# A change to a kernel

A Trainium2 kernel in Tile for eight cores. Each change is traced through the code before it is run; then its result is given, and at the end why.

## The inputs

From the reference program:

~~~python
kernel_name = 'mk_sandwich_d2_jaxref_r4_734202'
~~~

The reference program's inputs, by name, type and shape, before any split over the cores:

~~~text
L0_attn_x: bfloat16 [4, 1024, 256]
L0_attn_Wq: bfloat16 [256, 256]
L0_attn_Wk: bfloat16 [256, 256]
L0_attn_Wv: bfloat16 [256, 256]
L0_ffn_theta: bfloat16 [256, 256]
L0_ffn_phi: bfloat16 [256, 256]
L0_ffn_theta_noise: bfloat16 [256, 256]
L0_ffn_phi_noise: bfloat16 [256, 256]
L1_attn_w_qkv: bfloat16 [3, 16, 16, 256]
L1_attn_w_o: bfloat16 [256, 256]
L1_ffn_w1_w: bfloat16 [1024, 256]
L1_ffn_w1_s: bfloat16 [1024]
L1_ffn_w2_w: bfloat16 [1024, 256]
L1_ffn_w2_s: bfloat16 [1024]
L1_ffn_h1_w: bfloat16 [1024, 1024]
L1_ffn_h1_s: bfloat16 [1024]
L1_ffn_h2_w: bfloat16 [1024, 1024]
L1_ffn_h2_s: bfloat16 [1024]
L1_ffn_w3_w: bfloat16 [256, 1024]
L1_ffn_w3_s: bfloat16 [256]
~~~

## The kernel

This version passes the check below.

~~~python
import math
from contextlib import nullcontext
import ml_dtypes
import numpy as np
import concourse.bass as bass
import concourse.tile as tile
from concourse import mybir
BF = mybir.dt.bfloat16
F32 = mybir.dt.float32
ACT = mybir.ActivationFunctionType
ALU = mybir.AluOpType
AX = mybir.AxisListType
GROUPS = [list(range(8))]
SAFE = 0.92
LAG = 3
EPS = 1e-5
ALL8 = ("core_a", "core_b", "hbm")
def input_shard_spec():
    return {
        "L0_attn_x": (("core_a", "core_b"), None, None),
        "L1_ffn_w1_w": (ALL8, None),
        "L1_ffn_w2_w": (ALL8, None),
        "L1_ffn_h1_w": (ALL8, None),
        "L1_ffn_h2_w": (ALL8, None),
        "L1_ffn_w3_w": (None, ALL8),
        "L1_ffn_w1_s": (ALL8,),
        "L1_ffn_w2_s": (ALL8,),
        "L1_ffn_h1_s": (ALL8,),
        "L1_ffn_h2_s": (ALL8,),
    }
def const_table():
    t = np.zeros((2, 128, 192), np.float32)
    i = np.arange(128)
    q = np.arange(64)
    for j in range(2):
        ok = (i[None, :] <= i[:, None]) if j == 1 else (i[None, :] < i[:, None])
        t[j, :, 0:128] = np.where(ok, 0.0, -1e30)
        t[j, 0:64, 128:192] = q[:, None] <= q[None, :]
        t[j, 64:128, 128:192] = (q[:, None] <= q[None, :]) if j == 1 else (q[:, None] < q[None, :])
    return t.astype(ml_dtypes.bfloat16)
def diag_table():
    t = np.zeros((2, 128, 2, 2, 64), np.float32)
    q = np.arange(128)[:, None]
    for j in range(2):
        for b in range(2):
            k = 64 * b + np.arange(64)[None, :]
            t[j, :, b, 0] = np.where(k <= q, 0.0, -1e30)
            t[j, :, b, 1] = np.where((k <= q) if j == 1 else (k < q), 0.0, -1e30)
    return t.reshape(2, 128, 2, 128).astype(ml_dtypes.bfloat16)
def static_table():
    t = np.zeros((128, 264), np.float32)
    i = np.arange(128)
    t[:, 0:128] = np.eye(128)
    t[:, 128:256] = np.where(i[None, :] <= i[:, None], 0.0, -1e30)
    t[:, 256:264] = i[:, None] // 16 == np.arange(8)[None, :]
    return t.astype(ml_dtypes.bfloat16)
def kernel(tc, ins, outs):
    nc = tc.nc
    out = outs[0]
    V, S, P, G, D = nc.vector, nc.scalar, nc.tensor, nc.gpsimd, nc.sync
    with (
        tc.sbuf_pool(name="cst", bufs=1) as cst,
        tc.sbuf_pool(name="wk", bufs=2) as wk,
        tc.psum_pool(name="ps", bufs=1) as ps,
    ):
        def psA(shape, dt=F32, name="pa"):
            return ps.tile(shape, dt, name=name, tag="pa", bufs=3)
        def psS(shape, dt=F32, name="pS"):
            return ps.tile(shape, dt, name=name, tag="pS", bufs=2)
        def copy(eng, out, in_):
            (eng.copy if eng is S else eng.tensor_copy)(out=out, in_=in_)
        jd = D.partition_id() % 2
        jp = P.partition_id() % 2
        pid_g = G.partition_id()
        jg = pid_g % 2
        ctab = nc.inline_tensor(const_table(), name="ctab")
        stab = nc.inline_tensor(static_table(), name="stab")
        xb = cst.tile([128, 4, 2, 256], BF, name="xb")
        x_src = ins["L0_attn_x"][0].rearrange("(w p two) d -> p w two d", p=128, two=2)
        CS = cst.tile([128, 264], BF, name="CS")
        for w in range(2):
            D.dma_start(out=xb[:, 2 * w:2 * w + 2], in_=x_src[:, 2 * w:2 * w + 2])
            if w == 0:
                D.dma_start(out=CS[:], in_=stab[:])
        ang = [cst.tile([128, 2, 512], BF, name=f"ang{n}") for n in range(2)]
        D.dma_start(out=ang[1][:, 0], in_=ins["L0_ffn_phi"].rearrange("(b p) d -> p b d", p=128))
        D.dma_start(out=ang[1][:, 1], in_=ins["L0_ffn_phi_noise"].rearrange("(b p) d -> p b d", p=128))
        e0 = cst.tile([128, 4096], BF, name="e0")
        e1 = cst.tile([128, 4096], BF, name="e1")
        wqkv_n = e1[:, 2048:3584].rearrange("p (b m) -> p b m", b=6)
        D.dma_start(out=wqkv_n, in_=ins["L1_attn_w_qkv"].rearrange("q h k m -> (q h k) m").rearrange("(b p) m -> p b m", p=128))
        C = cst.tile([128, 192], BF, name="C")
        D.dma_start(out=C[:], in_=ctab[bass.ds(jd, 1)].rearrange("o p c -> (o p) c"))
        ident = CS[:, 0:128]
        mbias = [CS[:, 128:256], C[:, 0:128]]
        hmask = CS[:, 256:264]
        mask01 = C[:, 128:192]
        def load(nm, src, shape, eng, dt=BF):
            t = cst.tile(shape, dt, name=nm)
            eng.dma_start(out=t[:], in_=src)
            return t
        wqk_n = e1[:, 0:1024].rearrange("p (n b d) -> p n b d", n=2, b=2)
        S.dma_start(out=wqk_n[:, 0], in_=ins["L0_attn_Wq"].rearrange("(b p) d -> p b d", p=128))
        S.dma_start(out=wqk_n[:, 1], in_=ins["L0_attn_Wk"].rearrange("(b p) d -> p b d", p=128))
        S.dma_start(out=ang[0][:, 0], in_=ins["L0_ffn_theta"].rearrange("(b p) d -> p b d", p=128))
        S.dma_start(out=ang[0][:, 1], in_=ins["L0_ffn_theta_noise"].rearrange("(b p) d -> p b d", p=128))
        wv_n = load("wv_n", ins["L0_attn_Wv"].rearrange("(b p) d -> p b d", p=128), [128, 2, 256], S)
        wo_n = load("wo_n", ins["L1_attn_w_o"].rearrange("(b p) d -> p b d", p=128), [128, 2, 256], D)
        w12_n = cst.tile([128, 2, 256], BF, name="w12_n")
        D.dma_start(out=w12_n[:, 0], in_=ins["L1_ffn_w1_w"][:])
        D.dma_start(out=w12_n[:, 1], in_=ins["L1_ffn_w2_w"][:])
        h_n = cst.tile([128, 2, 1024], BF, name="h_n")
        D.dma_start(out=h_n[:, 0], in_=ins["L1_ffn_h1_w"][:])
        D.dma_start(out=h_n[:, 1], in_=ins["L1_ffn_h2_w"][:])
        sc_b = cst.tile([128, 6], BF, name="sc_b")
        D.dma_start(out=sc_b[:, 4:6], in_=ins["L1_ffn_w3_s"].rearrange("(b p) -> p b", p=128))
        w3_n = load("w3_n", ins["L1_ffn_w3_w"].rearrange("(b p) i -> p b i", p=128), [128, 2, 128], D)
        for n, k in enumerate(["w1_s", "w2_s", "h1_s", "h2_s"]):
            D.dma_start(out=sc_b[:, n:n + 1], in_=ins["L1_ffn_" + k].rearrange("(p b) -> p b", b=1))
        epsb = cst.tile([128, 1], F32, name="epsb")
        V.memset(epsb[:], EPS)
        floor = cst.tile([128, 1], F32, name="floor")
        V.memset(floor[:], 2.0 ** -60)
        csT = cst.tile([128, 2, 512], BF, name="csT")
        MAGIC = 12582912.0
        bia = cst.tile([128, 2], F32, name="bia")
        G.memset(bia[:, 0:1], 0.25)
        G.memset(bia[:, 1:2], MAGIC)
        S.preload_act_table_set("silu_and_others")
        def mean_var(src, mv):
            st = wk.tile([128, 6], F32, name="st", tag="st", bufs=8)
            V.bn_stats(out=st[:], in_=src)
            V.bn_aggr(out=mv, in_=st[:])
        def rstd_of(var, n, eps=True):
            r = wk.tile([128, n], F32, name="rstd", tag="rstd", bufs=8)
            S.activation(out=r[:], in_=var, func=ACT.Ln, bias=epsb[:] if eps else 0.0)
            S.activation(out=r[:], in_=r[:], func=ACT.Exp, scale=-0.5)
            return r
        def rstd_newton(var, n, eps=True, between=lambda n: None):
            v, y, t = (wk.tile([128, n], F32, name="nw" + c, tag="nw" + c, bufs=4) for c in "vyt")
            if eps:
                V.tensor_scalar(out=v[:], in0=var, scalar1=EPS, scalar2=None, op0=ALU.add)
                var = v[:]
            between(0)
            V.tensor_scalar(out=t[:].bitcast(mybir.dt.int32), in0=var.bitcast(mybir.dt.int32), scalar1=1, scalar2=None, op0=ALU.arith_shift_right)
            between(1)
            V.tensor_scalar(out=y[:].bitcast(mybir.dt.int32), in0=t[:].bitcast(mybir.dt.int32), scalar1=-1, scalar2=0x5F3759DF, op0=ALU.mult, op1=ALU.add)
            for i in range(2):
                between(2 + 3 * i)
                V.scalar_tensor_tensor(out=t[:], in0=y[:], scalar=-0.5, in1=y[:], op0=ALU.mult, op1=ALU.mult)
                between(3 + 3 * i)
                V.tensor_tensor(out=t[:], in0=t[:], in1=var, op=ALU.mult)
                between(4 + 3 * i)
                V.scalar_tensor_tensor(out=y[:], in0=t[:], scalar=1.5, in1=y[:], op0=ALU.add, op1=ALU.mult)
            return y
        def rstd_row(var, n, eps=True):
            assert n == 1 and eps
            v, y, t = (wk.tile([128, 1], F32, name="nr" + c, tag="nw" + c, bufs=4) for c in "vyt")
            I32 = mybir.dt.int32
            V.tensor_scalar(out=v[:], in0=var, scalar1=EPS, scalar2=256.0, op0=ALU.add, op1=ALU.mult)
            V.tensor_scalar(out=t[:].bitcast(I32), in0=v[:].bitcast(I32), scalar1=1, scalar2=None, op0=ALU.arith_shift_right)
            V.tensor_scalar(out=y[:].bitcast(I32), in0=t[:].bitcast(I32), scalar1=-1, scalar2=0x5F3759DF, op0=ALU.mult, op1=ALU.add)
            for c in (3.0, 12.0):
                V.scalar_tensor_tensor(out=t[:], in0=v[:], scalar=y[:], in1=y[:], op0=ALU.mult, op1=ALU.mult)
                V.tensor_scalar(out=y[:], in0=t[:], scalar1=c, scalar2=y[:], op0=ALU.subtract, op1=ALU.mult)
            return y
        def transpose_group(blocks, dst, eng):
            pt = psA([128, len(blocks), 128], BF, name="wtp")
            for i, b in enumerate(blocks):
                P.transpose(out=pt[:, i], in_=b, identity=ident)
            copy(eng, dst, pt[:])
        wqkT = e1[:, 1024:2048].rearrange("p (n b d) -> p n b d", n=2, b=2)
        A = cst.tile([128, 2, 256], BF, name="A")
        xn = e0[:, 0:2048].rearrange("p (w s d) -> p w s d", s=2, w=4)
        xnT = e0[:, 2048:4096].rearrange("p (k s q) -> p k s q", k=2, s=2)
        GT = cst.tile([128, 2, 512], BF, name="GT")
        xo = cst.tile([128, 4, 256], BF, name="xo")
        mv0 = cst.tile([128, 8, 2], F32, name="mv0")
        ta, tu = ([wk.tile([128, 512], F32, name=f"ang_{c}", tag="f2k", bufs=4) for _ in range(2)] for c in "au")
        def stat(hf, i):
            mean_var(xb[:, 2 * hf + i // 2, i % 2], mv0[:, 4 * hf + i])
        def norm(hf, r0):
            for i in range(4):
                V.tensor_scalar(out=xn[:, 2 * hf + i // 2, i % 2], in0=xb[:, 2 * hf + i // 2, i % 2],
                                scalar1=mv0[:, 4 * hf + i, 0:1], scalar2=r0[:, 4 * hf + i:4 * hf + i + 1], op0=ALU.subtract, op1=ALU.mult)
        def xpose(hf):
            for s in range(2):
                transpose_group([xn[:, 2 * hf + w, s, 128 * k:128 * (k + 1)] for k in range(2) for w in range(2)],
                                xnT[:, :, s, 256 * hf:256 * hf + 256].rearrange("p k (w q) -> p k w q", w=2), S)
        def turns(n, eng):
            if eng is S:
                S.activation(out=ta[n][:], in_=ta[n][:], func=ACT.Identity, scale=1.0 / (2 * math.pi), bias=bia[:, 0:1] if n == 0 else 0.0)
                S.activation(out=tu[n][:], in_=ta[n][:], func=ACT.Identity, bias=bia[:, 1:2])
            else:
                V.tensor_scalar(out=ta[n][:], in0=ta[n][:], scalar1=1.0 / (2 * math.pi), scalar2=0.0 if n else 0.25, op0=ALU.mult, op1=ALU.add)
                V.tensor_scalar(out=tu[n][:], in0=ta[n][:], scalar1=MAGIC, scalar2=None, op0=ALU.add)
        def angle(n):
            V.scalar_tensor_tensor(out=ta[n][:], in0=tu[n][:], scalar=-MAGIC, in1=ta[n][:], op0=ALU.add, op1=ALU.subtract)
        def gram(hf):
            for jb in range(2):
                pG = psA([128, 256], name="pG")
                for ib in range(2):
                    P.matmul(out=pG[:], lhsT=A[:, ib, 128 * jb:128 * (jb + 1)],
                             rhs=xnT[:, ib, bass.ds(jp, 1), 256 * hf:256 * (hf + 1)].rearrange("p o q -> p (o q)"), start=ib == 0, stop=ib == 1)
                copy(S if jb else V, GT[:, jb, 256 * hf:256 * (hf + 1)], pG[:])
        ET = mybir.EngineType
        wqkvT = cst.tile([128, 2, 768], BF, name="wqkvT")
        absG = e1[:, 3584:4096]
        ok8 = cst.tile([8, 2], BF, name="ok8")
        G.memset(ok8[:, 1:2], 1.0)
        safe_i = cst.tile([1, 1], mybir.dt.int32, name="safe_i")
        gmax = cst.tile([8, 1], F32, name="gmax")
        def qkvT():
            for k in range(2):
                transpose_group([wqkv_n[:, b, 128 * k:128 * (k + 1)] for b in range(6)], wqkvT[:, k].rearrange("p (b q) -> p b q", b=6), S)
        def grams():
            pg = psA([128, 4, 128], name="pgram")
            for b in range(4):
                for k in range(2):
                    P.matmul(out=pg[:, b], lhsT=wqkvT[:, k, 128 * b:128 * (b + 1)], rhs=wqkvT[:, k, 128 * b:128 * (b + 1)], start=k == 0, stop=k == 1)
            S.activation(out=absG, in_=pg[:].rearrange("p b q -> p (b q)"), func=ACT.Abs)
        def safety():
            pr = psA([8, 512], name="prow")
            P.matmul(out=pr[:], lhsT=hmask, rhs=absG, start=True, stop=True)
            V.tensor_reduce(out=gmax[:], in_=pr[:], axis=AX.X, op=ALU.max)
            V.tensor_scalar(out=ok8[:, 0:1], in0=gmax[:], scalar1=SAFE, scalar2=None, op0=ALU.is_le)
            pc = psA([1, 1], name="pcnt")
            P.matmul(out=pc[:], lhsT=ok8[:, 0:1], rhs=ok8[:, 1:2], start=True, stop=True)
            V.tensor_copy(out=safe_i[:], in_=pc[:])
        hm = cst.tile([128, 8, 128], BF, name="hm")
        peh = [cst.tile([128, 8, 128], BF, name=f"peh{n}") for n in range(2)]
        kT = [cst.tile([128, 2, 2, 128], BF, name=f"kT{t}") for t in range(4)]
        va = [cst.tile([128, 2, 16, 17], BF, name=f"va{t}") for t in range(4)]
        with tc.manual_schedule(engines={ET.Activation, ET.Pool, ET.DVE, ET.PE}):
            for n in range(2):
                G.memset(peh[n][:], 0.0)
            for t in range(4):
                G.memset(va[t][:], 1.0)
            for n in range(2):
                transpose_group([wqk_n[:, n, ib, 128 * db:128 * (db + 1)] for db in range(2) for ib in range(2)],
                                wqkT[:, n].rearrange("p a (b q) -> p (a b) q", b=2), S)
            for n in range(2):
                G.tensor_tensor(out=ta[n][:], in0=ang[n][:, 0], in1=ang[n][:, 1], op=ALU.add)
            G.tensor_copy(out=hm[:], in_=hmask.unsqueeze(2).to_broadcast([128, 8, 128]))
            G.tensor_copy(out=xo[:], in_=xb[:, :, bass.ds(jg, 1)].rearrange("p w o d -> p w (o d)"))
            for i in range(8):
                stat(i // 4, i % 4)
            r0 = rstd_newton(mv0[:, :, 1], 8)
            for ib in range(2):
                pA = psA([128, 256])
                for db in range(2):
                    P.matmul(out=pA[:], lhsT=wqkT[:, 0, db, 128 * ib:128 * (ib + 1)], rhs=wqkT[:, 1, db], start=db == 0, stop=db == 1)
                S.mul(out=A[:, ib], in_=pA[:], mul=1.0 / 16)
            turns(0, S)
            qkvT()
            norm(0, r0)
            norm(1, r0)
            xpose(0)
            xpose(1)
            grams()
            angle(0)
            turns(1, V)
            angle(1)
            gram(0)
            safety()
            S.activation(out=tu[0][:], in_=ta[0][:], func=ACT.Sin, scale=-6.283185)
            S.activation(out=csT[:, :, 256:512], in_=ta[1][:].rearrange("p (b o) -> p b o", b=2), func=ACT.Sin, scale=-6.283185)
            G.tensor_scalar(out=csT[:, :, 0:256], in0=tu[0][:].rearrange("p (b o) -> p b o", b=2), scalar1=-1.0, scalar2=None, op0=ALU.add)
            S.preload_act_table_set("natural_log_exp_and_others")
            gram(1)
        safe = nc.values_load(safe_i[:], min_val=0, max_val=8)
        made = {}
        def once(shape, dt, name):
            if name not in made:
                made[name] = cst.tile(shape, dt, name=name)
            return made[name]
        def body(guard):
            def centre(dst, src, eng, nm):
                for b in range(2):
                    mv = once([128, 2], F32, name=f"cm_{nm}{b}")
                    mean_var(src[b], mv[:])
                    eng.tensor_scalar(out=dst[b], in0=src[b], scalar1=mv[:, 0:1], scalar2=None, op0=ALU.subtract)
            def post_ln(src, res, dst, var_extra=None, rstd=rstd_of, evac=False):
                mv = wk.tile([128, 2], F32, name="mv", tag="mv", bufs=8)
                mean_var(src, mv[:])
                if evac:
                    e = wk.tile([128, 256], F32, name="evac", tag="z", bufs=3)
                    S.copy(out=e[:], in_=src)
                    src = e[:]
                if var_extra is not None:
                    V.tensor_tensor(out=mv[:, 1:2], in0=mv[:, 1:2], in1=var_extra, op=ALU.add)
                r = rstd(mv[:, 1:2], 1, eps=var_extra is None)
                V.scalar_tensor_tensor(out=dst, in0=src, scalar=r[:], in1=res, op0=ALU.mult, op1=ALU.add)
            def pre_norm_T(x, dst, eng, rstd=rstd_of):
                mv = wk.tile([128, 2], F32, name="mvp", tag="mv", bufs=8)
                mean_var(x, mv[:])
                r = rstd(mv[:, 1:2], 1)
                xnb = wk.tile([128, 256], BF, name="xnb", tag="xnb", bufs=3)
                V.tensor_scalar(out=xnb[:], in0=x, scalar1=mv[:, 0:1], scalar2=r[:], op0=ALU.subtract, op1=ALU.mult)
                transpose_group([xnb[:, 128 * k:128 * (k + 1)] for k in range(2)], dst, eng)
            x2 = [once([128, 256], F32, name=f"x2_{t}") for t in range(4)]
            x2kv = [once([128, 2, 2, 2, 64], BF, name=f"x2kv{t}") for t in range(4)]
            xs = [once([128, 2, 128], BF, name=f"xs{t}") for t in range(4)]
            xall = [once([128, 8, 256], BF, name=f"xall{t}") for t in range(4)]
            kvc = {}
            def layer0(t):
                nk = 128 * (t + 1)
                sp = psS([128, 2, 512])
                for s in range(2):
                    for k in range(2):
                        P.matmul(out=sp[:, s, 0:nk], lhsT=GT[:, k, 128 * t:128 * (t + 1)], rhs=xnT[:, k, s, 0:nk], start=k == 0, stop=k == 1)
                        if k == 0:
                            P.matmul(out=sp[:, s, nk - 128:nk], lhsT=ident, rhs=mbias[s], start=False, stop=False, skip_group_check=True)
                nm = wk.tile([128, 1], F32, name="nm", bufs=4)
                V.tensor_reduce(out=nm[:], in_=sp[:, :, 0:nk], axis=AX.XY, op=ALU.max, negate=True)
                yield
                pr = wk.tile([128, 2, 512], BF, name="pr")
                sm = wk.tile([128, 1], F32, name="sm", bufs=4)
                S.activation(out=pr[:, :, 0:nk], in_=sp[:, :, 0:nk], func=ACT.Exp, bias=nm[:], accum_out=sm[:])
                yield
                prT = wk.tile([128, 2, 4, 128], BF, name="prT")
                pt = psA([128, 2, 4, 128], BF, name="prt")
                for s in range(2):
                    for w in range(t + 1):
                        P.transpose(out=pt[:, s, w], in_=pr[:, s, 128 * w:128 * (w + 1)], identity=ident)
                for s in range(2):
                    copy(V if s else S, prT[:, s, 0:t + 1], pt[:, s, 0:t + 1])
                yield
                U = wk.tile([128, 2, 128], BF, name="U")
                pu = psA([128, 2, 128], name="pu")
                for db in range(2):
                    for s in range(2):
                        for w in range(t + 1):
                            P.matmul(out=pu[:, db], lhsT=xn[:, w, s, 128 * db:128 * (db + 1)], rhs=prT[:, s, w],
                                     start=(s == 0 and w == 0), stop=(s == 1 and w == t))
                copy(S, U[:], pu[:])
                yield
                py = ps.tile([128, 256], F32, name="py", tag="pa", bufs=3)
                for db in range(2):
                    P.matmul(out=py[:], lhsT=U[:, db], rhs=wv[:, db], start=db == 0, stop=db == 1)
                se = wk.tile([128, 1], F32, name="se", bufs=4)
                V.tensor_scalar(out=se[:], in0=sm[:], scalar1=sm[:], scalar2=EPS, op0=ALU.mult, op1=ALU.mult)
                x1 = wk.tile([128, 256], F32, name="x1", bufs=4)
                post_ln(py[:], xo[:, t], x1[:], var_extra=se[:], evac=True)
                yield
                x1T = wk.tile([128, 2, 128], BF, name="x1T", bufs=2)
                pre_norm_T(x1[:], x1T[:], S)
                yield
                pf = psS([128, 512], name="pf")
                for k in range(2):
                    P.matmul(out=pf[:], lhsT=x1T[:, k], rhs=csT[:, k], start=k == 0, stop=k == 1)
                sq = wk.tile([128, 512], F32, name="sq", tag="f2k", bufs=4)
                S.activation(out=sq[:], in_=pf[:], func=ACT.Square)
                z = wk.tile([128, 256], F32, name="z", tag="z", bufs=3)
                V.tensor_tensor(out=z[:], in0=sq[:, 0:256], in1=sq[:, 256:512], op=ALU.add)
                S.activation(out=z[:], in_=z[:], func=ACT.Ln, bias=floor[:])
                S.activation(out=z[:], in_=z[:], func=ACT.Exp, scale=0.5)
                yield
                mv = wk.tile([128, 2], F32, name="mvz", tag="mv", bufs=8)
                mean_var(z[:], mv[:])
                r = rstd_of(mv[:, 1:2], 1)
                x2s = wk.tile([128, 256], F32, name="x2s", bufs=4)
                V.scalar_tensor_tensor(out=x2s[:], in0=z[:], scalar=r[:], in1=x1[:], op0=ALU.mult, op1=ALU.add)
                sh = wk.tile([128, 1], F32, name="sh", bufs=4)
                V.tensor_tensor(out=sh[:], in0=mv[:, 0:1], in1=r[:], op=ALU.mult)
                yield
                pre_norm_T(x2s[:], xs[t][:], S)
                with tc.collective(replica_groups=GROUPS, shared_outs=[xall[t][:]], sems=1, stream=f"xc{t}") as cc:
                    inc = cc.remote_dma_broadcast_einops(
                        xall[t][:], xs[t][:].rearrange("p k q -> p (k q)"), remote_sem=cc.sems[0], repeat="R p f -> S p R f")
                    cc.wait_inc(cc.sems[0], inc, acquire=[xall[t][:]])
                V.tensor_copy(out=x2kv[t][:, :, :, 0], in_=xs[t][:].rearrange("p k (b q) -> p k b q", b=2))
                yield
                kvc[t] = G.tensor_copy(out=x2kv[t][:, :, :, 1],
                              in_=xall[t][:].rearrange("p (a j) f -> p a j f", j=2)[:, bass.ds(pid_g // 2, 1), bass.ds(1 - jg, 1)].rearrange("p a j (k b q) -> p (a j k) b q", k=2, b=2))
                with tc.issue_after(kvc[1 if t else 0].ins):
                    G.tensor_scalar(out=x2[t][:], in0=x2s[:], scalar1=sh[:], scalar2=None, op0=ALU.subtract)
                yield
            woT = once([128, 2, 256], BF, name="woT")
            wo_c = once([128, 2, 256], BF, name="wo_c")
            send = once([128, 22, 128], BF, name="send")
            wall = once([128, 8, 22, 128], BF, name="wall")
            w3_s = once([128, 2, 128], BF, name="w3_s")
            w3_c = once([128, 2, 128], BF, name="w3_c")
            def wtp(blocks, dst, eng):
                pt = ps.tile([128, len(blocks), 128], BF, name="wtp2", tag="acc", bufs=1)
                for i, b in enumerate(blocks):
                    P.transpose(out=pt[:, i], in_=b, identity=ident)
                copy(eng, dst, pt[:])
            scf = once([128, 6], F32, name="scf")
            def weights():
                V.tensor_copy(out=scf[:], in_=sc_b[:])
                V.tensor_scalar(out=w12_n[:, 0], in0=w12_n[:, 0], scalar1=scf[:, 0:1], scalar2=None, op0=ALU.mult)
                V.tensor_scalar(out=w12_n[:, 1], in0=w12_n[:, 1], scalar1=scf[:, 1:2], scalar2=0.5, op0=ALU.mult, op1=ALU.mult)
                for n in range(2):
                    V.tensor_scalar(out=h_n[:, n], in0=h_n[:, n], scalar1=scf[:, 2 + n:3 + n], scalar2=None, op0=ALU.mult)
                wtp([wo_n[:, b, 128 * k:128 * (k + 1)] for k in range(2) for b in range(2)],
                    wo_c[:].rearrange("p k (b q) -> p (k b) q", b=2), S)
                centre([woT[:, b] for b in range(2)], [wo_c[:, b] for b in range(2)], G, "wo")
                yield
                wtp([w12_n[:, n, 128 * k:128 * (k + 1)] for n in range(2) for k in range(2)], send[:, 0:4], V)
                yield
                for n in range(2):
                    wtp([h_n[:, n, 128 * k:128 * (k + 1)] for k in range(8)], send[:, 4 + 8 * n:12 + 8 * n], V if n else S)
                    yield
                for b in range(2):
                    S.activation(out=w3_s[:, b], in_=w3_n[:, b], func=ACT.Copy, scale=scf[:, 4 + b:5 + b])
                wtp([w3_s[:, b] for b in range(2)], w3_c[:], S)
                mv3 = once([128, 2], F32, name="mv3")
                mean_var(w3_c[:].rearrange("p b q -> p (b q)"), mv3[:])
                G.tensor_scalar(out=send[:, 20:22], in0=w3_c[:], scalar1=mv3[:, 0:1], scalar2=None, op0=ALU.subtract)
                yield
            if guard:
                dbias = once([128, 2, 128], BF, name="dbias")
                D.dma_start(out=dbias[:], in_=nc.inline_tensor(diag_table(), name="dtab")[bass.ds(jd, 1)].rearrange("o p b k -> (o p) b k"))
            x3 = [once([128, 256], F32, name=f"x3_{t}") for t in range(4)]
            x3T = [once([128, 2, 256], BF, name=f"x3T{t}") for t in range(2)]
            qms = {}
            last_exp = [None]
            def qkv_q(t):
                pq = psA([128, 2, 128], name="pq")
                for T in range(2):
                    for k in range(2):
                        P.matmul(out=pq[:, T], lhsT=wqkvT[:, k, 128 * T:128 * (T + 1)], rhs=xs[t][:, k], start=k == 0, stop=k == 1)
                qs = wk.tile([128, 2, 128], BF, name="qs")
                V.tensor_scalar(out=qs[:], in0=pq[:], scalar1=0.25, scalar2=None, op0=ALU.mult)
                qms[t] = qm = wk.tile([128, 2, 8, 128], BF, name="qm")
                for T in range(2):
                    (G if t == 3 or t == 2 and T else V).tensor_tensor(out=qm[:, T], in0=hm[:], in1=qs[:, T].unsqueeze(1).to_broadcast([128, 8, 128]), op=ALU.mult)
            def qkv_kv(t):
                pk = psA([128, 2, 256], name="pk")
                for T in range(2):
                    for k in range(2):
                        P.matmul(out=pk[:, T], lhsT=wqkvT[:, k, 256 + 128 * T:256 + 128 * (T + 1)],
                                 rhs=x2kv[t][:, k].rearrange("p b s q -> p (b s q)"), start=k == 0, stop=k == 1)
                copy(V, kT[t][:].rearrange("p T b q -> p T (b q)"), pk[:])
                pv = psA([128, 2, 256], name="pv")
                for b in range(2):
                    for k in range(2):
                        P.matmul(out=pv[:, b], lhsT=x2kv[t][:, k, b].rearrange("p s q -> p (s q)"), rhs=wqkvT[:, k, 512:768], start=k == 0, stop=k == 1)
                copy(S if t < 2 else V, va[t][:, :, :, 0:16], pv[:].rearrange("p b (h c) -> p b h c", c=16))
            def attend_max(t, acc, hooks):
                qm, nb, n = qms[t], 2 * t + 2, 0
                for T in range(2):
                    for h in range(8):
                        sp = psS([128, 8, 128], name="sp")
                        for kb in range(nb):
                            P.matmul(out=sp[:, kb], lhsT=qm[:, T, h], rhs=kT[kb // 2][:, T, kb % 2], start=True, stop=kb < 2 * t)
                            if kb >= 2 * t:
                                P.matmul(out=sp[:, kb], lhsT=ident, rhs=dbias[:, kb % 2], start=False, stop=True)
                        nm = wk.tile([128, 1], F32, name="nm", bufs=4)
                        V.tensor_reduce(out=nm[:], in_=sp[:, 0:nb], axis=AX.XY, op=ALU.max, negate=True)
                        pe, pT = (wk.tile([128, 8, 128], BF, name="pe", bufs=4) for _ in range(2))
                        last_exp[0] = S.activation(out=pe[:, 0:nb], in_=sp[:, 0:nb], func=ACT.Exp, bias=nm[:])
                        pt = psA([128, 8, 128], BF, name="pt")
                        for kb in range(nb):
                            P.transpose(out=pt[:, kb], in_=pe[:, kb], identity=ident)
                        V.tensor_copy(out=pT[:, 0:nb], in_=pt[:, 0:nb])
                        for kb in range(nb):
                            P.matmul(out=acc[:, 8 * T + h], lhsT=pT[:, kb], rhs=va[kb // 2][:, kb % 2, 8 * T + h],
                                     start=T == h == kb == 0, stop=kb == nb - 1, skip_group_check=True)
                        if n in hooks:
                            hooks[n]()
                        n += 1
                        yield
            def attend(t, acc, hooks):
                qm = qms[t]
                units = [(kb, T) for kb in range(2 * t + 2) for T in range(2)]
                pend = []
                def scores(kb, T):
                    half = kb == 2 * t + 1
                    q0 = 64 if half else 0
                    sp = psS([128, 8, 128], name="sp")
                    for g in range(2):
                        P.matmul(out=sp[:, 4 * g:4 * g + 4, q0:128], lhsT=kT[kb // 2][:, T, kb % 2],
                                 rhs=qm[:, T, 4 * g:4 * g + 4, q0:128], start=True, stop=True)
                    pe = peh[T] if half else wk.tile([128, 8, 128], BF, name="pe", bufs=4)
                    last_exp[0] = S.activation(out=pe[:, :, q0:128], in_=sp[:, :, q0:128], func=ACT.Exp)
                    if kb >= 2 * t:
                        V.tensor_tensor(out=pe[:, :, q0:q0 + 64], in0=pe[:, :, q0:q0 + 64],
                                        in1=mask01.unsqueeze(1).to_broadcast([128, 8, 64]), op=ALU.mult)
                    return pe
                def values(kb, T, pe):
                    for h in range(8):
                        P.matmul(out=acc[:, 8 * T + h], lhsT=pe[:, h], rhs=va[kb // 2][:, kb % 2, 8 * T + h],
                                 start=kb == 0 and T == 0 and h == 0, stop=kb == 2 * t + 1, skip_group_check=True)
                for n, (kb, T) in enumerate(units):
                    pend.append((kb, T, scores(kb, T)))
                    if len(pend) > 2:
                        values(*pend.pop(0))
                    if n in hooks:
                        hooks[n]()
                    yield
                for p in pend:
                    values(*p)
            def finish_a(t, acc):
                rc = wk.tile([128, 16], F32, name="rc")
                V.reciprocal(out=rc[:], in_=acc[:, :, 16])
                at = wk.tile([128, 16, 16], BF, name="at")
                V.tensor_tensor(out=at[:], in0=acc[:, :, 0:16], in1=rc[:].unsqueeze(2).to_broadcast([128, 16, 16]), op=ALU.mult)
                return at[:].rearrange("p h c -> p (h c)")
            def finish_b(t, atf, rstd=rstd_of):
                aT = wk.tile([128, 2, 128], BF, name="aT")
                transpose_group([atf[:, 128 * k:128 * (k + 1)] for k in range(2)], aT[:], V)
                po = psA([128, 256], name="po")
                for k in range(2):
                    P.matmul(out=po[:], lhsT=aT[:, k], rhs=woT[:, k], start=k == 0, stop=k == 1)
                post_ln(po[:], x2[t][:], x3[t][:], rstd=rstd)
            def finish_c(t, rstd=rstd_of):
                pre_norm_T(x3[t][:], x3T[t // 2][:, :, 128 * (t % 2):128 * (t % 2) + 128], V, rstd=rstd)
            hs = [e[:].rearrange("p (k q) -> p k q", k=8) for e in (e1, e0, e1)]
            def gate(rs, t0, t1, busy=False):
                n, m = 128 * (t1 - t0), len(rs)
                c0, q0 = 128 * t0, 128 * (t0 % 2)
                if busy:
                    pp = [psA([128, m, n], name=f"p{i}") for i in (1, 2)]
                else:
                    p12 = psS([128, 2, 512], name="p12")
                    pp = [p12[:, i, 0:m * n].rearrange("p (m n) -> p m n", m=m) for i in range(2)]
                for i in range(2):
                    for j, r in enumerate(rs):
                        for k in range(2):
                            P.matmul(out=pp[i][:, j], lhsT=wall[:, r, 2 * i + k], rhs=x3T[t0 // 2][:, k, q0:q0 + n], start=k == 0, stop=k == 1)
                a = wk.tile([128, m, n], F32, name="th", tag="f2k", bufs=4)
                S.activation(out=a[:], in_=pp[0][:], func=ACT.Tanh, scale=0.5)
                V.scalar_tensor_tensor(out=a[:], in0=a[:], scalar=1.0, in1=pp[0][:], op0=ALU.add, op1=ALU.mult)
                V.tensor_tensor(out=hs[0][:, rs[0]:rs[0] + m, c0:c0 + n], in0=pp[1][:], in1=a[:], op=ALU.mult)
            def hidden(n, rs, t0, t1):
                w, m = 128 * (t1 - t0), len(rs)
                c0 = 128 * t0
                ph = psS([128, m, w], name="ph")
                for j, r in enumerate(rs):
                    for k in range(8):
                        P.matmul(out=ph[:, j], lhsT=wall[:, r, 4 + 8 * n + k], rhs=hs[n][:, k, c0:c0 + w], start=k == 0, stop=k == 7)
                return S.activation(out=hs[n + 1][:, rs[0]:rs[0] + m, c0:c0 + w], in_=ph[:], func=ACT.Gelu)
            def groups(n):
                return [list(range(i, i + n)) for i in range(0, 8, n)]
            N = rstd_row
            tail = []
            def attn_main():
                qkv_q(0)
                qkv_q(1)
                qkv_kv(0)
                qkv_kv(1)
                yield
                prev = None
                for t in range(4):
                    acc = ps.tile([128, 16, 17], F32, name="acc", tag="acc", bufs=1)
                    hooks = {}
                    if t == 1:
                        hooks[1] = lambda: qkv_q(2)
                        hooks[4] = lambda: qkv_kv(2)
                    if t == 2:
                        hooks[0] = lambda: qkv_q(3)
                        hooks[1] = lambda: qkv_kv(3)
                    if t:
                        b = 2 if t == 3 else 3
                        hooks[b] = lambda t=t, a=prev: finish_b(t - 1, a, rstd=N)
                        hooks[b + (4 if t == 3 else 2)] = lambda t=t: finish_c(t - 1, rstd=N)
                    if t == 3:
                        with tc.issue_after(last_exp[0].ins):
                            S.preload_act_table_set("exp_and_others")
                        for i, rs in enumerate(groups(2)):
                            hooks[(1, 4, 8, 10)[i]] = lambda rs=rs: gate(rs, 0, 2, busy=True)
                    yield from (attend_max if guard else attend)(t, acc, hooks)
                    prev = finish_a(t, acc)
                tail.append(prev)
            wv = once([128, 2, 256], BF, name="wv")
            centre([wv[:, b] for b in range(2)], [wv_n[:, b] for b in range(2)], G, "wv")
            wgen, agen = weights(), attn_main()
            first, second = [[layer0(t) for t in p] for p in ((0, 1), (2, 3))]
            n = 0
            while first or second:
                for g in first + (second if n >= LAG else []):
                    with tc.high_priority() if g in first else nullcontext():
                        ended = next(g, g) is g
                    if ended:
                        (first if g in first else second).remove(g)
                n += 1
                if n <= 2 or n >= 6:
                    with tc.high_priority(offset=-400):
                        next(wgen, None)
                if not first:
                    for _ in range(4):
                        next(agen)
            for _ in wgen:
                pass
            last_send = [i for i in nc.cur_bb.bb.instructions if 'RemoteDMA' in type(i).__name__ and i.engine == ET.Pool][-1]
            with tc.issue_after(last_send), tc.collective(replica_groups=GROUPS, shared_outs=[wall[:]], sems=1, stream="wc") as cc:
                inc = cc.remote_dma_broadcast_einops(
                    wall[:].rearrange("p r b q -> p r (b q)"), send[:].rearrange("p b q -> p (b q)"), remote_sem=cc.sems[0], repeat="R p f -> S p R f")
                cc.wait_inc(cc.sems[0], inc, acquire=[wall[:]])
            for _ in agen:
                pass
            with tc.issue_after(last_exp[0].ins):
                S.preload_act_table_set("gelu_and_others")
            g2, g4 = groups(2), groups(4)
            hidden(0, g2[0], 0, 2)
            finish_b(3, tail[0], rstd=N)
            gate(g4[0], 2, 3, busy=True)
            hidden(0, g2[1], 0, 2)
            finish_c(3, rstd=N)
            gate(g4[1], 2, 3, busy=True)
            hidden(0, g2[2], 0, 2)
            hidden(0, g2[3], 0, 2)
            for i, rs in enumerate(g2):
                if i < 2:
                    gate(g4[i], 3, 4, busy=True)
                hidden(1, rs, 0, 2)
            gat = [xb[:].rearrange("p w two d -> p (w two) d"), h_n[:].rearrange("p n (b d) -> p (n b) d", d=256)]
            gat += [once([128, 8, 256], BF, name=f"gat{t}")[:] for t in (2, 3)]
            def last_mm(t, pf, ks):
                for k in ks:
                    P.matmul(out=pf[:], lhsT=hs[2][:, k, 128 * t:128 * (t + 1)], rhs=wall[:, k, 20:22].rearrange("p b q -> p (b q)"), start=k == 0, stop=k == 7)
            def last(t, rstd, pf=None):
                if pf is None:
                    pf = psA([128, 256], name="pf3")
                    last_mm(t, pf, range(8))
                o = wk.tile([128, 256], BF, name="o", bufs=4)
                post_ln(pf[:], x3[t][:], o[:], rstd=rstd)
                with tc.collective(replica_groups=GROUPS, shared_outs=[gat[t]], sems=1, stream=f"gc{t}") as cc:
                    inc = cc.remote_dma_broadcast_einops(gat[t], o[:], remote_sem=cc.sems[0], repeat="R p f -> S p R f")
                    cc.wait_inc(cc.sems[0], inc, acquire=[gat[t]])
                dst = out.rearrange("b (w p two) d -> w p b two d", p=128, two=2)[t]
                D.dma_start(out=dst, in_=gat[t].rearrange("p (b two) d -> p b two d", two=2))
            for i, rs in enumerate(g2):
                hidden(0, rs, 2, 4)
                if i < 2:
                    last(i, rstd_row)
            for rs in g4:
                hidden(1, rs, 2, 3)
            pf = None
            for i, rs in enumerate((range(4), (4, 5), (6, 7))):
                if i == 2:
                    pf = psA([128, 256], name="pf3")
                    last_mm(3, pf, range(4))
                g = hidden(1, list(rs), 3, 4)
                if i == 0:
                    last(2, rstd_row)
            last_mm(3, pf, range(4, 8))
            with tc.issue_after(g.ins):
                S.preload_act_table_set("natural_log_exp_and_others")
            last(3, rstd_of, pf)
        with tc.If(safe == 8, preferred_fallthrough_block=True) as cmp:
            with tc.block(schedule_with_timeline_sim=True):
                body(False)
        with cmp.Else():
            body(True)
~~~

## The check

Each version is built for the chip and then run in the instruction-level simulator with its race detector on. The run must end, and the outputs must be finite and agree with the reference within bounds. A version can fail by a data race, a semaphore race, a deadlock, NaN or inf, wrong values, a read of memory that it has not written, or a refusal by the build. The simulator fills memory that was never written with NaN and refuses most reads of bytes that still belong to an earlier tile. Tile gives a tile its slot at its first write; tiles of one tag take their slots in the order in which the code first writes them, while other ready work may be reordered; a deadlock over slots is found when the kernel is built.

## Change 1, to the kernel above

~~~diff
--- before.py
+++ after.py
@@ -127,12 +127,15 @@
         G.memset(bia[:, 0:1], 0.25)
         G.memset(bia[:, 1:2], MAGIC)
         S.preload_act_table_set("silu_and_others")
+        lane = ["e"]
+        def small(n, name):
+            return wk.tile([128, n], F32, name=name, tag=f"{name}{lane[0]}", bufs=8 if lane[0] == "e" else 4)
         def mean_var(src, mv):
-            st = wk.tile([128, 6], F32, name="st", tag="st", bufs=8)
+            st = small(6, "st")
             V.bn_stats(out=st[:], in_=src)
             V.bn_aggr(out=mv, in_=st[:])
         def rstd_of(var, n, eps=True):
-            r = wk.tile([128, n], F32, name="rstd", tag="rstd", bufs=8)
+            r = small(n, "rstd")
             S.activation(out=r[:], in_=var, func=ACT.Ln, bias=epsb[:] if eps else 0.0)
             S.activation(out=r[:], in_=r[:], func=ACT.Exp, scale=-0.5)
             return r
@@ -275,16 +278,17 @@
                 made[name] = cst.tile(shape, dt, name=name)
             return made[name]
         def body(guard):
+            lane[0] = "a"
             def centre(dst, src, eng, nm):
                 for b in range(2):
                     mv = once([128, 2], F32, name=f"cm_{nm}{b}")
                     mean_var(src[b], mv[:])
                     eng.tensor_scalar(out=dst[b], in0=src[b], scalar1=mv[:, 0:1], scalar2=None, op0=ALU.subtract)
             def post_ln(src, res, dst, var_extra=None, rstd=rstd_of, evac=False):
-                mv = wk.tile([128, 2], F32, name="mv", tag="mv", bufs=8)
+                mv = small(2, "mv")
                 mean_var(src, mv[:])
                 if evac:
-                    e = wk.tile([128, 256], F32, name="evac", tag="z", bufs=3)
+                    e = wk.tile([128, 256], F32, name="evac", tag=f"z{lane[0]}", bufs=1)
                     S.copy(out=e[:], in_=src)
                     src = e[:]
                 if var_extra is not None:
@@ -292,10 +296,10 @@
                 r = rstd(mv[:, 1:2], 1, eps=var_extra is None)
                 V.scalar_tensor_tensor(out=dst, in0=src, scalar=r[:], in1=res, op0=ALU.mult, op1=ALU.add)
             def pre_norm_T(x, dst, eng, rstd=rstd_of):
-                mv = wk.tile([128, 2], F32, name="mvp", tag="mv", bufs=8)
+                mv = small(2, "mv")
                 mean_var(x, mv[:])
                 r = rstd(mv[:, 1:2], 1)
-                xnb = wk.tile([128, 256], BF, name="xnb", tag="xnb", bufs=3)
+                xnb = wk.tile([128, 256], BF, name="xnb", tag=f"xnb{lane[0]}", bufs=2 if lane[0] == "a" else 1)
                 V.tensor_scalar(out=xnb[:], in0=x, scalar1=mv[:, 0:1], scalar2=r[:], op0=ALU.subtract, op1=ALU.mult)
                 transpose_group([xnb[:, 128 * k:128 * (k + 1)] for k in range(2)], dst, eng)
             x2 = [once([128, 256], F32, name=f"x2_{t}") for t in range(4)]
@@ -326,7 +330,7 @@
                 for s in range(2):
                     copy(V if s else S, prT[:, s, 0:t + 1], pt[:, s, 0:t + 1])
                 yield
-                U = wk.tile([128, 2, 128], BF, name="U")
+                U = wk.tile([128, 2, 128], BF, name="U", tag=f"U{t}", bufs=1)
                 pu = psA([128, 2, 128], name="pu")
                 for db in range(2):
                     for s in range(2):
@@ -343,7 +347,7 @@
                 x1 = wk.tile([128, 256], F32, name="x1", bufs=4)
                 post_ln(py[:], xo[:, t], x1[:], var_extra=se[:], evac=True)
                 yield
-                x1T = wk.tile([128, 2, 128], BF, name="x1T", bufs=2)
+                x1T = wk.tile([128, 2, 128], BF, name="x1T", tag=f"x1T{t}", bufs=1)
                 pre_norm_T(x1[:], x1T[:], S)
                 yield
                 pf = psS([128, 512], name="pf")
@@ -351,12 +355,12 @@
                     P.matmul(out=pf[:], lhsT=x1T[:, k], rhs=csT[:, k], start=k == 0, stop=k == 1)
                 sq = wk.tile([128, 512], F32, name="sq", tag="f2k", bufs=4)
                 S.activation(out=sq[:], in_=pf[:], func=ACT.Square)
-                z = wk.tile([128, 256], F32, name="z", tag="z", bufs=3)
+                z = wk.tile([128, 256], F32, name="z", tag=f"z{lane[0]}", bufs=1)
                 V.tensor_tensor(out=z[:], in0=sq[:, 0:256], in1=sq[:, 256:512], op=ALU.add)
                 S.activation(out=z[:], in_=z[:], func=ACT.Ln, bias=floor[:])
                 S.activation(out=z[:], in_=z[:], func=ACT.Exp, scale=0.5)
                 yield
-                mv = wk.tile([128, 2], F32, name="mvz", tag="mv", bufs=8)
+                mv = small(2, "mv")
                 mean_var(z[:], mv[:])
                 r = rstd_of(mv[:, 1:2], 1)
                 x2s = wk.tile([128, 256], F32, name="x2s", bufs=4)
@@ -569,22 +573,28 @@
             centre([wv[:, b] for b in range(2)], [wv_n[:, b] for b in range(2)], G, "wv")
             wgen, agen = weights(), attn_main()
             first, second = [[layer0(t) for t in p] for p in ((0, 1), (2, 3))]
+            tile_of = {g: t for t, g in enumerate(first + second)}
             n = 0
             while first or second:
                 for g in first + (second if n >= LAG else []):
+                    lane[0] = tile_of[g]
                     with tc.high_priority() if g in first else nullcontext():
                         ended = next(g, g) is g
                     if ended:
                         (first if g in first else second).remove(g)
                 n += 1
                 if n <= 2 or n >= 6:
+                    lane[0] = "w"
                     with tc.high_priority(offset=-400):
                         next(wgen, None)
+                lane[0] = "a"
                 if not first:
                     for _ in range(4):
                         next(agen)
+            lane[0] = "w"
             for _ in wgen:
                 pass
+            lane[0] = "a"
             last_send = [i for i in nc.cur_bb.bb.instructions if 'RemoteDMA' in type(i).__name__ and i.engine == ET.Pool][-1]
             with tc.issue_after(last_send), tc.collective(replica_groups=GROUPS, shared_outs=[wall[:]], sems=1, stream="wc") as cc:
                 inc = cc.remote_dma_broadcast_einops(
~~~

### Trace

1. The diff, in order.
- `lane`, `small`: new helper; `st` and `rstd` get tags per lane, 8 slots for lane "e", otherwise 4.
- `body`: `lane[0] = "a"` on entry.
- `post_ln`: `mv` through `small`; `evac` goes from tag `z` with 3 slots to `z{lane}` with 1.
- `pre_norm_T`: `mv` likewise; `xnb` goes from 3 slots to `xnb{lane}`, 2 for "a" and otherwise 1.
- `layer0`: `U` and `x1T` become `U{t}` and `x1T{t}` with 1 slot; `z` becomes `z{lane}` with 1; `mvz` goes through `small`.
- Driver loop: `tile_of` and assignments to `lane[0]`. No PSUM tag, semaphore, shape or engine operand changes.

2. Does the lane hold the right value when a tile is made? `tile_of = {g: t for t, g in enumerate(first + second)}` gives generators 0, 1 the lanes 0, 1 and second's generators lanes 2, 3. On trip n=0 the loop sets lane 0, advances tile 0, sets lane 1, advances tile 1. Then "w" is set for `next(wgen, None)` and "a" afterwards. At n=3 (`LAG = 3`) lanes 2 and 3 join. After `first` empties, `next(agen)` runs under "a". The last drain of `wgen` sets "w", then "a" returns for `agen`, `finish_b(3)` and `last`. A generator body runs only inside `next`, so each tile gets its owner's lane. The second `body(True)` call resets to "a" and builds a new dictionary. Names are in order.

3. Can one slot of `z{lane}` lock? Tile 0 writes `e` with `S.copy(out=e[:], in_=src)` and last reads it in `V.scalar_tensor_tensor(out=dst, in0=src, ...)` inside the same `post_ln`. `z` is first written two yields later by `V.tensor_tensor(out=z[:], in0=sq[:, 0:256], ...)`, which depends on `x1` through `x1T` and `pf`. The release of `e` therefore needs nothing from `z`. `z` itself ends at the `x2s` instruction. No later `z0` tile exists in that body. No cycle.

4. Can `xnb`, `U`, `x1T` lock? Lane 0 writes `xnb` for `x1`, its transposes read it, and the next `xnb0` is made from `x2s`, which depends on those transposes. `U{t}` and `x1T{t}` are written once per body and read by the matmuls that follow. In lane "a", `finish_c` makes one `xnb` per tile over two slots, each released by its two transposes. These chains point only forward.

5. Are four slots enough for `st` and `mv`? `bn_aggr` reads `st` directly after `bn_stats`, so its release waits on the next VectorE instruction. Lane "e" has eight `stat` calls and eight slots. In a layer lane there are four statistics (`x1`, `xnb`, `z`, the last norm), so `st0` and `mv0` are each used four times per body for four slots; `rstd0` also four times. The pool tag `mv0` belongs to `wk` and the tile `mv0` to `cst`, so they do not meet. All reads come after the same tile's write: `bn_aggr(out=mv, ...)` writes both columns before any use. This closes.

6. Space: is there room? Bytes per partition, small tiles padded to 32. `cst`, set-up part: `xb` 4096, `CS` 544, `ang` 4096, `e0` and `e1` 16384, `C` 384, `wv_n`, `wo_n`, `w12_n` 3072, `h_n` 4096, `sc_b` 32, `w3_n` 512, `epsb` and `floor` 64, `csT` 2048, `bia` 32, `A` 1024, `GT` 2048, `xo` 2048, `mv0` 64, `wqkvT` 3072, `ok8`, `safe_i`, `gmax` 96, `hm` 2048, `peh` 4096, `kT` 4096, `va` 4352. Sum 58304.
`once` part: four `cm_` 128, `x2` 4096, `x2kv` 4096, `xs` 2048, `xall` 16384, `woT` and `wo_c` 2048, `send` 5632, `wall` 45056, `w3_s` and `w3_c` 1024, `scf` and `mv3` 64, `dbias` 512, `x3` 4096, `x3T` 2048, `gat2` and `gat3` 8192, `wv` 1024. Sum 96448. Together 154752.

7. `wk` before the change: `st`, `rstd`, `mv` 768; three `nw` tags 384; `f2k` 8192; `z` 3072; `xnb` 1536; `nm`, `sm`, `se`, `sh` 512; `pr` 4096; `prT` 4096; `U` 1024; `x1T` 1024; `x1` 4096; `x2s` 4096; `qs` 1024; `qm` 8192; `pe` 8192; `rc` 128; `at` 1024; `aT` 1024; `o` 2048. Sum 54528. The total before is 209280. The Trainium skill's SBUF page puts usable space at about 208 KiB, 224 active less 16 for DMA descriptors, which is 212992. The passing kernel leaves 3712.

8. Growth. `st`: lanes e (8), 0 to 3, w and a (4 each) make 32 slots against 8, +768. `rstd`: lanes 0 to 3 and a (from `last(3, rstd_of, pf)`) make 20 against 8, +384; `mv` the same, +384. `z`: four lanes of 1024 against 3072, +1024; no `za`, since `evac=True` is only in `layer0`. `xnb`: 4 + 2 slots of 512 against 3, +1536. `U`: four against two, +1024. `x1T`: four against two, +1024. Total +6144, giving 215424, which is 2432 above 212992.

9. Could the padding mislead? With exact sizes, the base falls by about 1284 to 207996 and the growth is 576 + 48 + 96 + 4608 = 5328. The total is 213324, still 332 over. Both bodies share the same tags, which is already counted once; a tag keeps its slots whether or not they are live together.

10. Weighing: data flow, slot order and names close. What remains is the space sum, which exceeds the limit under both ways of counting, by a thin margin in one. The forecast is a refusal at allocation, before any instruction runs; the doubt lies in the "about" of the 208 KiB figure.

Verdict before the run: the build refuses it (chance of passing: 20 in 100).

### Result

The version was refused by the build.

~~~text
ValueError: Not enough space for pool "wk" with 59.25 kb per partition, max_allocated=0 in MemoryType.SB. There was 56.71875 kb per partition left
Pool allocated at kernel.py:78
~~~

## Trying a fix

Step 8 found it. Its 54528 plus 6144 is 60672 bytes, the message's 59.25 kb for "wk". The 56.71875 kb left is 58080, 160 below the trace's estimate, so at least 2592 bytes must go, while every tag stays per lane.

~~~diff
--- before.py
+++ after.py
@@ -130,5 +130,5 @@
         lane = ["e"]
         def small(n, name):
-            return wk.tile([128, n], F32, name=name, tag=f"{name}{lane[0]}", bufs=8 if lane[0] == "e" else 4)
+            return wk.tile([128, n], F32, name=name, tag=f"{name}{lane[0]}", bufs=8 if lane[0] == "e" else 2)
         def mean_var(src, mv):
             st = small(6, "st")
@@ -348,5 +348,5 @@
                 post_ln(py[:], xo[:, t], x1[:], var_extra=se[:], evac=True)
                 yield
-                x1T = wk.tile([128, 2, 128], BF, name="x1T", tag=f"x1T{t}", bufs=1)
+                x1T = wk.tile([128, 2, 128], BF, name="x1T", tag=f"U{t}", bufs=1)
                 pre_norm_T(x1[:], x1T[:], S)
                 yield
~~~

Sharing U{t} saves four slots of 512 bytes: x1T depends on x1, hence on the py matmuls that last read U. Two small slots in six st, five rstd and five mv lanes save 32 slots, 1024 bytes. The pool becomes 57600 against 58080. Reuse waits only on earlier readers, so no slot cycle appears. The remaining risk is a scheduling or data fault hidden by the refusal. Chance of passing: 88 in 100.

The patched version passed the check.

The run confirms that `wk` at 57600 bytes fits and that the slot sharing passes the check; the patched version was not run on a chip. The patch cures the fault. It gives up `x1T{t}` as a tag of its own and half of the `small` slots outside lane "e", so statistics in one lane can wait sooner for a slot. No run tested either hunk alone, though neither saving alone reaches 2592.

## Why change 1 failed

The fault is space in SBUF, as the trace and the try count it. A tag keeps all its slots for the pool's whole life, sized to its largest tile, whether or not they are live together. Before the change, lanes rotated through shared tags, and the kernel kept 3552 bytes free.

On a chip. The build refuses this version, so no program exists and nothing reaches a chip.

The trace in hindsight. Steps 7 and 8 decided it, and their `wk` totals hold.

Step 7, "leaves 3712": the true room is 58080 − 54528 = 3552. Step 8, "2432 above 212992": the shortfall is 2592. Both miss 160 bytes. The printed `cst` tiles do sum to 154752, so where those 160 go is not printed.

Step 9, "falls by about 1284": unpadded sizes save 1256, giving 208024, then 213352, which is 360 over, not "332 over". The reported pool size fits 32-byte padding and settles that door; the reported room settles step 10's doubt about the "about".

The refused version never ran, so the closures on lanes and slots in steps 2 to 5 had no test there. The patched version keeps the lanes and passes, but with two slots where step 5 counts four, and with `U{t}` shared where step 4 has one tile per body.

To carry over. When one rotating tag is split into tags per lane or per tile, multiply slots by padded size for every lane that reaches the helper, and compare the growth with what the passing kernel leaves, since tags add up even when their uses never overlap.
